# A change to a kernel

A Trainium2 kernel in raw Bass. Each change is traced through the code before it is run; then its result is given, and at the end why.

## The inputs

From the reference program:

~~~python
kernel_name = 'mk_adj_ffn_d1_adj_r2_4711d5'
~~~

The reference program's inputs, by name, type and shape:

~~~text
x: float32 [8, 1024, 128]
adj: float32 [8, 1024, 1024]
L0_gnn_W1: float32 [5, 128, 256]
L0_gnn_b1: float32 [5, 256]
L0_gnn_W2: float32 [5, 256, 128]
L0_gnn_b2: float32 [5, 128]
L0_gnn_fusion_w: float32 [5]
L0_ffn_Wr: float32 [128, 8]
L0_ffn_br: float32 [8]
L0_ffn_ln_g: float32 [8, 128]
L0_ffn_ln_b: float32 [8, 128]
L0_ffn_W1: float32 [8, 128, 512]
L0_ffn_b1: float32 [8, 512]
L0_ffn_W2: float32 [8, 512, 128]
L0_ffn_b2: float32 [8, 128]
~~~

## The kernel

This version passes the check below. Parts that the changes do not touch are left out, as marked.

~~~python
from contextlib import ExitStack
import numpy as np
import concourse.bass as bass
import concourse.mybir as mybir
ALU = mybir.AluOpType
ACT = mybir.ActivationFunctionType
F32 = mybir.dt.float32
F16 = mybir.dt.float16
BF16 = mybir.dt.bfloat16
I32 = mybir.dt.int32
U32 = mybir.dt.uint32
AX_X = mybir.AxisListType.X
P = 128
GROUPS = [list(range(25)), [0, 1, 2, 3, 4, 5, 6, 7, 8], [0, 9, 10, 11, 12, 13, 14],
          [6, 7, 8, 12, 13, 14], [3, 4, 5, 9, 10, 11]]
NODES = 25
SLOT = 32
# ... lines 18 to 21 left out
HALVES = 2
UNIT = HALVES * P
UNROLL = 6
SX = 11
# ... lines 26 to 36 left out
def build(nc, x, adj, gW1, gb1, gW2, gb2, fusion, Wr, br, ln_g, ln_b, W1, b1, W2, b2,
          both_in, member_in, out):
    B, S, D = x.shape
    E, _, H = W1.shape
    NG, _, GH = gW1.shape
# ... lines 42 to 44 left out
    HC = H // P
    GC = GH // P
    NU = units_bound(N, E)
    NIT = NU // UNROLL
    CAP = N + UNIT
    HSPLIT = (HC - 1) * UNIT
    HALF = B * SLOT // P
    BPH = P // SLOT
    K = NG * HALF
    NS = S // P
    LAST = NS - 1
    def tile_of(g):
        return (g + 1) % NS
    x_tiles = x.rearrange("b (j p) d -> j p b d", p=P)
# ... lines 59 to 62 left out
    with ExitStack() as ctx:
        def sb(name, shape, dt=F32):
            return ctx.enter_context(nc.sbuf_tensor(name, shape, dt))
        def sem(name):
            return ctx.enter_context(nc.semaphore(name))
        bank = [ctx.enter_context(nc.psum_tensor(f"bank{i}", [P, 512], F32)) for i in range(8)]
        res = sb("res", [P, NS, B, D])
        rows = sb("rows", [P, NS, B, W_ROW])
        parts = rows[:, :, :, 0:D].bitcast(F16)
# ... lines 72 to 81 stand in the diff
        ones = sb("ones", [P, P])
        ones16 = sb("ones16", [P, P], BF16)
        tri = sb("tri", [P, P], BF16)
        e_less = sb("e_less", [P, E])
        e_start = sb("e_start", [P, E])
        unit_no = sb("unit_no", [1, NU])
        delta = sb("delta", [P, 2 * B])
        stage = sb("stage", [P, P])
        cols = sb("cols", [P, 64])
        w1f = sb("w1f", [P, E * H])
        w2f = sb("w2f", [P, E * H])
# ... lines 93 to 100 left out
        wr_sb = sb("wr_sb", [P, E])
        br_b = sb("br_b", [P, E])
        b2rep = sb("b2rep", [P, D])
        logit = sb("logit", [P, B, E])
        eq = sb("eq", [P, B, E])
        best = sb("best", [P, B])
        top = sb("top", [P, 2, T])
        oh = sb("oh", [P, NS, B, 2, E])
        onehot = sb("onehot", [P, NS, B, E], BF16)
        count = sb("count", [P, E])
# ... lines 111 to 116 left out
        goh = sb("goh", [P, NS, B, E])
# ... lines 118 to 124 left out
        gx = sb("gx", [P, HALF, D])
        gsmall = sb("gsmall", [P, 64])
        gmean, gvar, grstd, gtmp = (gsmall[:, 2 * i:2 * i + 2] for i in range(4))
        gdeg, gdinv, gzero, gsafe = (gsmall[:, 10 + 10 * i:20 + 10 * i] for i in range(4))
        gstats = sb("gstats", [P, HALF, 6])
        fus = sb("fus", [P, NG])
        member = sb("member", [P, NG])
        gsc = sb("gsc", [P, 4])
        gb2r = sb("gb2r", [1, NG * D])
        gadd = sb("gadd", [NODES, B, D])
        SHARED = 8716
        shared = sb("shared", [P, SHARED])
        def carver(limit):
            at = [0]
            def take(n):
                at[0] += n
                assert at[0] <= limit
                return shared[:, at[0] - n:at[0]]
            return take
        take = carver(SHARED)
        gW1s = take(NG * GH)
        gW2s = take(NG * GC * D)
# ... lines 147 to 150 left out
        gboth = take(NG * P)
        gZ = take(HALF * P)
# ... lines 153 to 158 stand in the diff
        bT = take(2 * UNIT).bitcast(F16).rearrange("p (k w) -> p k w", k=2)
        hf = take(2 * HC * UNIT).rearrange("p (k h) -> p k h", k=2)
        hp = take(3 * HC * UNIT).bitcast(F16).rearrange("p (k a h) -> p k a h", k=3, a=2)
        kept = sb("kept", [P, NB, HALVES], U32)
        ob = take(NB * UNIT).rearrange("p (k a d) -> p k a d", k=NB, a=HALVES)
# ... lines 164 to 170 stand in the diff
        gadj_in = sem("gadj_in")
        gw_in = sem("gw_in")
        small_in = sem("small_in")
        w1_in = sem("w1_in")
        w2_in = sem("w2_in")
        b2_in = sem("b2_in")
# ... lines 177 to 179 left out
        consts = sem("consts")
        filled = sem("filled")
        v = sem("v")
        dve_stage = sem("dve_stage")
        fus_max = sem("fus_max")
        fus_exp = sem("fus_exp")
        gsqrt_in = sem("gsqrt_in")
# ... lines 187 to 196 left out
        go_done = sem("go_done")
# ... lines 198 to 213 stand in the diff
        rank_done = sem("rank_done")
# ... lines 215 to 219 left out
        total_done = sem("total_done")
# ... lines 221 to 226 stand in the diff
        wmax_T = sem("wmax_T")
# ... lines 228 to 232 left out
        blk_in = [sem(f"blk_in{k}") for k in range(NB)]
        blk_T = [sem(f"blk_T{k}") for k in range(NB)]
        ids_kept = [sem(f"ids_kept{k}") for k in range(NB)]
        bT_ready = [sem(f"bT_ready{k}") for k in range(NB)]
        up_done = [sem(f"up_done{k}") for k in range(NB)]
        gelu_done = [sem(f"gelu_done{k}") for k in range(NB)]
        hi_done = [sem(f"hi_done{k}") for k in range(NB)]
# ... lines 240 to 245 left out
        stored = [sem(f"stored{k}") for k in range(NB)]
        b2x_ready = sem("b2x_ready")
        GT_done = sem("GT_done")
        GT_ready = sem("GT_ready")
        bias_sum = sem("bias_sum")
        bias_added = sem("bias_added")
# ... lines 252 to 273 left out
        def at_end(k, lag, by=1, less=0):
            return by * (NIT + 1 + (k - lag) // UNROLL) - less
# ... lines 276 to 297 stand in the diff
            sp.wait_ge(gout_ready, 1)
            for b in range(B):
                p0 = SLOT * (b % BPH)
                sp.dma_start(gadd[:, b, :], gout[p0:p0 + NODES, b // BPH, :]).then_inc(gadd_in, 16)
            sp.wait_ge(table_ready, 1)
# ... lines 303 to 306 left out
            for i in range(2):
                sp.wait_ge(sent_first[i], 16 * T // 2)
            sp.wait_ge(sent_second, 16 * T)
            sp.wait_ge(padded, 16 * (E + 1))
            def load(u, k, done):
                row = sp.value_load(unit_row[0:1, bass.ds(u, 1)], min_val=0, max_val=E * CAP)
                if done(k, UNROLL) is not None:
                    sp.wait_ge(blk_T[k], done(k, UNROLL))
                    sp.wait_ge(ids_kept[k], done(k, UNROLL))
# ... lines 316 to 318 left out
            for k in range(NB):
                sp.wait_ge(stored[k], 16 * HALVES * NIT)
            for g in range(NS):
                if g >= YB:
                    sp.wait_ge(summed, g - YB + 1)
                for h in range(2):
                    b0, b1_ = h * B // 2, (h + 1) * B // 2
                    sp.dma_start(yb[:, g % YB, b0:b1_, :], picked_tiles[tile_of(g)][:, b0:b1_, :]).then_inc(y_in[g % YB], 16)
        @block.gpsimd
        def _(po):
# ... lines 329 to 384 left out
            def store(k, lag, done):
# ... lines 386 to 389 left out
                for a in range(HALVES):
                    po.indirect_dma_start(picked, bass.IndirectOffsetOnAxis(ap=kept[:, n, a:a + 1], axis=0),
                                          ob[:, n, a, :], None, bounds_check=2 * N - 1,
                                          oob_is_err=False).then_inc(stored[n], 16)
# ... lines 394 to 398 left out
            for lag in (3, 2, 1):
# ... lines 400 to 422 stand in the diff
                    act.activation(grstd, gtmp, ACT.Sqrt).then_inc(gsqrt_out, 1)
                else:
                    act.activation(gdinv, gsafe, ACT.Sqrt).then_inc(gsqrt_out, 1)
            def gnn_hidden():
                act.wait_ge(cols_ready, 1)
                for n in range(NG * GC):
                    if n % 2 == 0:
                        act.wait_ge(h1_done, n // 2 + 1)
# ... lines 431 to 454 stand in the diff
                    ins = act.activation(w1f[:, e * H:(e + 1) * H], w1f[:, e * H:(e + 1) * H], ACT.Copy,
                                         scale=cols[:, 32 + e:33 + e])
                ins.then_inc(folded, 1)
            def weight_parts():
                act.wait_ge(scales_ready, 1)
                for dst, src, s in ((w1p, w1f, 0), (w2p, w2f, 3)):
# ... lines 461 to 486 stand in the diff
                                       min_val=0, max_val=(E - 1) * HC, skip_runtime_bounds_check_because=TABLE_MIN)
# ... lines 488 to 490 left out
                for c in range(HC):
                    ins = act.activation(hf[:, k % 2, c * UNIT:(c + 1) * UNIT],
                                         bank[2 * (k % 2) + c // 2][:, (c % 2) * UNIT:(c % 2 + 1) * UNIT], ACT.Gelu,
                                         bias=b1T[:, bass.ds(first + c, 1)], scale=scl[:, 2:3])
                ins.then_inc(gelu_done[k], 1)
# ... lines 496 to 501 left out
            for g in range(NS):
                act.wait_ge(summed, g + 1)
                act.dma_start(out_tiles[tile_of(g)], res[:, g]).then_inc(out_sent, 16)
            act.wait_ge(out_sent, 16 * NS)
# ... lines 506 to 515 stand in the diff
                ins.then_inc(s, 1)
                ve.wait_ge(s, told[s.name])
            def newton(r, y, tmp):
                after(ve.tensor_tensor(tmp, r, r, ALU.mult))
# ... lines 520 to 528 stand in the diff
                after(ve.tensor_tensor(var_, var_, tmp_, ALU.add))
                tell(ve.reciprocal(tmp_, var_), need_sqrt)
            tell(ve.memset(stage[:, :], 0.0), dve_stage)
# ... lines 532 to 537 stand in the diff
                return a.rearrange("p (k o) -> p k o", o=1).to_broadcast([P, n, P])
            gA3 = gA.rearrange("p (k m) -> p k m", k=K)
            def gnn_moments():
                ve.wait_ge(gx_in, 16 * B)
# ... lines 542 to 552 stand in the diff
                after(ins)
                for h in range(HALF):
                    ins = ve.tensor_tensor(gA4[:, h], gZ[:, h * P:(h + 1) * P].rearrange("p (o m) -> p o m", o=1).to_broadcast([P, NG, P]),
# ... lines 556 to 567 left out
            def gnn_scale():
                ve.wait_ge(gsqrt_out, 2)
                newton(gdinv, gdeg, gsafe)
                after(ve.tensor_scalar(gzero, gzero, -1.0, 1.0, ALU.mult, ALU.add))
                after(ve.tensor_tensor(gdinv, gdinv, gzero, ALU.mult))
                tell(ve.tensor_tensor(gA3, gA3, spread(gdinv, K), ALU.mult), gA_ready)
# ... lines 574 to 580 left out
            def gnn_inputs():
                xa4 = xaT.rearrange("p (g h m) -> p g h m", g=NG, h=HALF)
# ... lines 583 to 588 stand in the diff
                    n = min(4, K - 4 * q)
                    ve.wait_ge(s2_done, q + 1)
                    ve.tensor_copy(gS2[:, 4 * q * P:(4 * q + n) * P], bank[q][:, 0:n * P]).then_inc(s2_ready, 1)
            def gnn_out(k):
                return bank[3 + k // 4][:, (k % 4) * P:(k % 4 + 1) * P] if k < 8 else bank[2][:, 256 + (k - 8) * P:256 + (k - 7) * P]
            def gnn_mix():
                ve.wait_ge(fus_exp, 1)
                after(ve.reciprocal(gsc[:, 2:3], gsc[:, 1:2]))
                after(ve.scalar_tensor_tensor(fus[:, :], fus[:, :], gsc[:, 2:3], member[:, :], ALU.mult, ALU.mult))
                for k in range(K):
                    if k % 4 == 0:
                        ve.wait_ge(go_done, k // 4 + 1)
                    ins = ve.tensor_scalar(gF[:, k * P:(k + 1) * P], gnn_out(k), 0.0,
# ... lines 602 to 605 left out
            def gnn_add():
# ... lines 607 to 666 stand in the diff
                after(ve.tensor_tensor(place[:, :, :], bank[7][:, 0:B * E].rearrange("p (t e) -> p t e", e=E),
                                       along(e_start[:, :]), ALU.add))
                after(ve.tensor_tensor(chosen[:, :, :, :], oh[:, g],
                                       place[:, :, :].rearrange("p t (o e) -> p t o e", o=1).to_broadcast([P, B, 2, E]), ALU.mult))
                after(ve.tensor_reduce(posf[:, :, :], chosen[:, :, :, :], AX_X, ALU.add))
# ... lines 672 to 678 stand in the diff
                tell(ve.tensor_reduce(wmax[:, 2:3], w2f[:, :], AX_X, ALU.max, apply_absolute_value=True), wmax_ready)
            def weight_top():
                ve.wait_ge(wmax_T, 1)
                after(ve.tensor_reduce(wdiag[:, 4:5], bank[1][0:4, 0:P], AX_X, ALU.max))
                tell(ve.tensor_scalar(wdiag[:, 0:4], ident[0:4, 0:4], wdiag[:, 4:5], None, ALU.mult), wdiag_ready)
# ... lines 684 to 694 left out
            def weight_rest():
                for i, (dst, src, s) in enumerate(((w1p, w1f, 0), (w2p, w2f, 3))):
                    ve.wait_ge(whi_ready, i + 1)
                    to = dst[:, :].rearrange("p (n a d) -> p n a d", a=2, d=P)
# ... lines 699 to 748 stand in the diff
            ve.tensor_tensor(ct_i[0:1, 1, :], bank[2][0:1, 0:E], e_start[0:1, :], ALU.add)
# ... lines 750 to 777 left out
            for i in range(2):
                ins = ve.tensor_tensor(oh[:, :, :, i, :], oh[:, :, :, i, :], gated(i), ALU.mult)
            after(ins)
            after(ve.tensor_tensor(goh[:, :, :, :], oh[:, :, :, 0, :], oh[:, :, :, 1, :], ALU.add))
            after(ve.tensor_scalar(gate[:, 0:2, :], gate[:, 0:2, :], scl[:, 4:5], None, ALU.mult))
            def turn(k, done):
                n = slot(k, -1)
                if done(k, 1) is not None:
                    ve.wait_ge(up_done[slot(k, 1)], done(k, 1))
# ... lines 787 to 826 left out
            for lag in (3, 2, 1):
                output_first(0, lag, at_end)
# ... lines 829 to 835 stand in the diff
                                  delta[:, :].rearrange("p (t o) -> p t o", o=1).to_broadcast([P, 2 * B, D]), ALU.mult), b2x_ready)
            for r in range(NS // 2):
                ve.wait_ge(GT_done, r + 1)
                tell(ve.tensor_copy(GT[:, :], bank[4][:, 0:P]), GT_ready)
                for q in range(4):
                    ve.wait_ge(bias_sum, 4 * r + q + 1)
                    to = res[:, 2 * r + q // 2, (q % 2) * 4:(q % 2) * 4 + 4, :]
                    tell(ve.tensor_tensor(to, to, bank[q][:, :].rearrange("p (t d) -> p t d", d=D), ALU.add), bias_added)
            for g in range(NS):
                ve.wait_ge(y_in[g % YB], 32 * (g // YB + 1))
                for i in range(2):
                    for b in range(B):
                        n = g * B + b
                        ins = ve.scalar_tensor_tensor(res[:, g, b, :], yb[:, g % YB, b, i * D:(i + 1) * D],
# ... lines 850 to 852 left out
                ins.then_inc(summed, 1)
        @block.tensor
        def _(pe):
            def gnn_turn():
                pe.wait_ge(gA_ready, 1)
                for k in range(K):
                    mm = pe.transpose(bank[k // 4][:, (k % 4) * P:(k % 4 + 1) * P], gA[:, k * P:(k + 1) * P], ident[:, :])
                    if k % 4 == 3 or k == K - 1:
                        mm.then_inc(gT_done, 1)
# ... lines 862 to 868 left out
            def gnn_hidden():
                pe.wait_ge(xaT_ready, 2 * HALF)
                for n in range(NG * GC):
                    g = n // GC
                    mm = pe.matmul(bank[n // 2][:, (n % 2) * 256:(n % 2) * 256 + HALF * P], gW1s[:, n * P:(n + 1) * P],
                                   xaT[:, g * HALF * P:(g + 1) * HALF * P], start=True, stop=True)
                    if n % 2:
                        mm.then_inc(h1_done, 1)
            def gnn_second():
                pe.wait_ge(h1_act, NG * GC)
                for k in range(K):
# ... lines 880 to 884 left out
                    if k % 4 == 3 or k == K - 1:
                        mm.then_inc(s2_done, 1)
            def gnn_out(k):
                return bank[3 + k // 4][:, (k % 4) * P:(k % 4 + 1) * P] if k < 8 else bank[2][:, 256 + (k - 8) * P:256 + (k - 7) * P]
            def gnn_last():
                pe.wait_ge(s2_ready, 3)
                for k in range(K):
                    pe.matmul(gnn_out(k), gNT[:, k * P:(k + 1) * P], gS2[:, k * P:(k + 1) * P], start=True, stop=False)
# ... lines 893 to 908 stand in the diff
                    pe.wait_ge(logit_read, g)
                for b in range(B):
                    mm = pe.matmul(bank[6][:, b * E:(b + 1) * E], xtT[:, b * P:(b + 1) * P], wr_sb[:, :],
                                   start=True, stop=True)
                mm.then_inc(logit_done, 1)
            def ranks(g):
                pe.wait_ge(onehot_ready, g + 1)
                pe.matmul(bank[7][:, 0:B * E], tri[:, :], onehot[:, g], start=True, stop=False)
                for b in range(B - 1):
                    n = B - 1 - b
                    pe.matmul(bank[7][:, (b + 1) * E:B * E], ones16[:, :],
                              onehot[:, g, b:b + 1, :].to_broadcast([P, n, E]), start=False, stop=False)
                pe.matmul(bank[7][:, 0:B * E], ones16[:, :],
                          counted[:, g:g + 1, :].to_broadcast([P, B, E]), start=False, stop=True).then_inc(rank_done, 1)
            def folded_bias():
                pe.wait_ge(w1_in, 16)
                pe.wait_ge(cols_ready, 1)
                for n in range(E * HC):
                    e = n // HC
                    mm = pe.matmul(bank[0][:, n:n + 1], w1f[:, n * P:(n + 1) * P], cols[:, 40 + e:41 + e],
                                   start=True, stop=True)
                mm.then_inc(bias_done, 1)
            def weight_top():
                pe.wait_ge(wmax_ready, 1)
                pe.transpose(bank[1][0:4, 0:P], wmax[:, :], ident[:, :]).then_inc(wmax_T, 1)
                pe.wait_ge(wdiag_ready, 1)
# ... lines 935 to 963 stand in the diff
            def turn_rows(n, loaded):
                pe.wait_ge(blk_in[n], loaded)
                for part in range(2):
                    for a in range(HALVES):
                        w = a * W_ROW + part * D // 2
                        o = (part * HALVES + a) * P // 2
                        mm = pe.transpose(bank[6 + n % 2][:, o:o + P // 2].bitcast(F16),
                                          blk[:, n, w:w + D // 2].bitcast(F16), ident16[:, :])
                mm.then_inc(blk_T[n], 1)
# ... lines 973 to 1024 left out
                    held[k + 1] = where(u + 1)
            unit_loop(pe, units)
            for lag in (2, 1):
                down(0, lag, at_end, held[UNROLL - lag])
            pe.wait_ge(b2x_ready, 1)
            for r in range(NS // 2):
                if r >= 1:
                    pe.wait_ge(GT_ready, r)
                pe.transpose(bank[4][:, 0:P], goh[:, 2 * r:2 * r + 2].rearrange("p g t e -> p (g t e)"),
                             ident[:, :]).then_inc(GT_done, 1)
                pe.wait_ge(GT_ready, r + 1)
                for q in range(4):
                    if r >= 1:
                        pe.wait_ge(bias_added, 4 * (r - 1) + q + 1)
                    pe.matmul(bank[q][:, :], GT[:, :], b2x[:, 4 * q:4 * q + 4, :], start=True, stop=True
                              ).then_inc(bias_sum, 1)
_INS = ['x', 'adj', 'L0_gnn_W1', 'L0_gnn_b1', 'L0_gnn_W2', 'L0_gnn_b2', 'L0_gnn_fusion_w', 'L0_ffn_Wr',
        'L0_ffn_br', 'L0_ffn_ln_g', 'L0_ffn_ln_b', 'L0_ffn_W1', 'L0_ffn_b1', 'L0_ffn_W2', 'L0_ffn_b2']
def kernel(**inputs):
    import numpy as _np
# ... lines 1045 to 1056 left out
~~~

## The check

Each version is built for the chip and then run in the instruction-level simulator with its race detector on. The run must end, and the outputs must be finite and agree with the reference within bounds. A version can fail by a data race, a semaphore race, a deadlock, NaN or inf, wrong values, a read of memory that it has not written, or a refusal by the build. The simulator fills memory that was never written with NaN and refuses most reads of bytes that still belong to an earlier tile.

## Change 1, to the kernel above

~~~diff
--- before.py
+++ after.py
@@ -72,10 +72,9 @@
         hi_part, lo_part = parts[:, :, :, 0:D], parts[:, :, :, D:2 * D]
         ids = rows[:, :, :, W_ID:W_ID + 1].bitcast(I32)
         xt = sb("xt", [P, 2, B, D])
-        xn = sb("xn", [P, B, D])
         xtT = sb("xtT", [P, B * P])
         stats = sb("stats", [P, 2, B, 6])
-        norm = sb("norm", [P, 4, 5, B])
+        norm = sb("norm", [P, 2, 5, 2, B])
         fill = sb("fill", [P, HALVES * W_ROW])
         ident = sb("ident", [P, P])
         ident16 = sb("ident16", [P, P], F16)
@@ -153,6 +152,10 @@
         gS2 = gA
         gF = xaT
         gout = take(HALF * D).rearrange("p (h d) -> p h d", h=HALF)
+        xn_second = take(B * D).rearrange("p (b d) -> p b d", b=B)
+        xn = [sb("xn_first", [P, B, D])[:, :, :], xn_second]
+        take = carver(SHARED)
+        b2x = take(2 * B * D).rearrange("p (t d) -> p t d", t=2 * B)
         take = carver(SHARED)
         NB = UNROLL
         blk = take(NB * HALVES * W_ROW).rearrange("p (k w) -> p k w", k=NB)
@@ -164,7 +167,6 @@
         YB = 3
         take = carver(SHARED)
         yb = take(YB * B * 2 * D).rearrange("p (k b w) -> p k b w", k=YB, b=B)
-        b2x = take(2 * B * D).rearrange("p (t d) -> p t d", t=2 * B)
         GT = sb("GT", [P, P])
         x_in = [sem(f"x_in{i}") for i in range(NS)]
         gx_in = sem("gx_in")
@@ -198,16 +200,15 @@
         gout_ready = sem("gout_ready")
         stage_T = sem("stage_T")
         cols_ready = sem("cols_ready")
-        sqrt1_in = sem("sqrt1_in")
-        sqrt1_out = sem("sqrt1_out")
-        sqrt2_in = sem("sqrt2_in")
-        sqrt2_out = sem("sqrt2_out")
+        sqrt_in = sem("sqrt_in")
+        sqrt_out = sem("sqrt_out")
+        norm_ready = sem("norm_ready")
         xt_ready = sem("xt_ready")
+        hi_ready = sem("hi_ready")
         xtT_done = sem("xtT_done")
         xtT_ready = sem("xtT_ready")
         logit_done = sem("logit_done")
         logit_read = sem("logit_read")
-        norm2_ready = sem("norm2_ready")
         xn_ready = sem("xn_ready")
         split_x = sem("split_x")
         onehot_ready = sem("onehot_ready")
@@ -221,6 +222,7 @@
         table_ready = sem("table_ready")
         gates_in = sem("gates_in")
         gates_exp = sem("gates_exp")
+        gelu_table = sem("gelu_table")
         bias_done = sem("bias_done")
         folded = sem("folded")
         wmax_ready = sem("wmax_ready")
@@ -276,22 +278,23 @@
         @block.sync
         def _(sp):
             sp.dma_start(res[:, 0], x_tiles[tile_of(0)]).then_inc(x_in[0], 16)
+            sp.dma_start(res[:, 1], x_tiles[tile_of(1)]).then_inc(x_in[1], 16)
             sp.wait_ge(zeroed, 2)
-            for b in range(B):
-                p0 = SLOT * (b % BPH)
-                sp.dma_start(gx[p0:p0 + NODES, b // BPH, :], x[b, 0:NODES, :]).then_inc(gx_in, 16)
+            for h in range(HALF):
+                for j in range(BPH):
+                    sp.dma_start(gx[SLOT * j:SLOT * j + NODES, h, :], x[h * BPH + j, 0:NODES, :]).then_inc(gx_in, 16)
+            sp.dma_start(res[:, 2], x_tiles[tile_of(2)]).then_inc(x_in[2], 16)
             for b in range(B):
                 p0 = SLOT * (b % BPH)
                 c0 = (b // BPH) * P + p0
                 sp.dma_start(gZ[p0:p0 + NODES, c0:c0 + NODES], adj[b, 0:NODES, 0:NODES]).then_inc(gadj_in, 16)
-            for g in range(1, NS):
+            for g in range(3, NS):
                 sp.dma_start(res[:, g], x_tiles[tile_of(g)]).then_inc(x_in[g], 16)
             sp.dma_start(w1f[:, :].rearrange("p (e h) -> p e h", e=E), W1.rearrange("e d h -> d e h")).then_inc(w1_in, 16)
-            for e in range(E):
-                sp.dma_start(w2f[:, e * H:(e + 1) * H].rearrange("p (c d) -> p c d", c=HC),
-                             W2[e].rearrange("(c p) d -> p c d", p=P)).then_inc(w2_in, 16)
-            for i in range(P // E):
-                sp.dma_start(b2rep[i * E:(i + 1) * E, :], b2).then_inc(b2_in, 16)
+            for e in range(0, E, 2):
+                sp.dma_start(w2f[:, e * H:(e + 2) * H].rearrange("p (n d) -> p n d", d=D),
+                             W2[e:e + 2].rearrange("e (c p) d -> p (e c) d", p=P)).then_inc(w2_in, 16)
+            sp.dma_start(b2rep[:, :], b2.rearrange("(o e) d -> o e d", o=1).to_broadcast([P // E, E, D])).then_inc(b2_in, 16)
             sp.wait_ge(filled, 2)
             sp.dma_start(pool[E * CAP:E * CAP + UNIT, :].rearrange("(p a) w -> p (a w)", p=P), fill[:, :]
                          ).then_inc(padded, 16)
@@ -400,23 +403,22 @@
                 store(0, lag, at_end)
         @block.scalar
         def _(act):
+            act.dma_start(wr_sb[:, :], Wr).then_inc(small_in, 16)
+            act.dma_start(br_b[:, :], br.rearrange("(o e) -> o e", o=1).to_broadcast([P, E])).then_inc(small_in, 16)
             act.wait_ge(dve_stage, 1)
             act.dma_start(stage[0:E * HC, :], b1.rearrange("e (c h) -> (e c) h", h=P)).then_inc(small_in, 16)
             act.dma_start(stage[32:32 + E, :], ln_g).then_inc(small_in, 16)
             act.dma_start(stage[40:40 + E, :], ln_b).then_inc(small_in, 16)
             act.dma_start(stage[48:48 + NG * GC, :], gb1.rearrange("g (c h) -> (g c) h", h=P)).then_inc(small_in, 16)
-            act.dma_start(wr_sb[:, :], Wr).then_inc(small_in, 16)
-            act.dma_start(br_b[:, :], br.rearrange("(o e) -> o e", o=1).to_broadcast([P, E])).then_inc(small_in, 16)
+            act.dma_start(gboth, both_in).then_inc(gw_in, 16)
             act.dma_start(fus[:, :], fusion.rearrange("(o g) -> o g", o=1).to_broadcast([P, NG])).then_inc(gw_in, 16)
             act.dma_start(member[:, :], member_in).then_inc(gw_in, 16)
-            act.dma_start(gboth, both_in).then_inc(gw_in, 16)
             act.dma_start(gW1s.rearrange("p (g h) -> p g h", g=NG), gW1.rearrange("g d h -> d g h")).then_inc(gw_in, 16)
-            for g in range(NG):
-                act.dma_start(gW2s[:, g * GC * D:(g + 1) * GC * D].rearrange("p (c d) -> p c d", c=GC),
-                              gW2[g].rearrange("(c p) d -> p c d", p=P)).then_inc(gw_in, 16)
+            act.dma_start(gW2s.rearrange("p (n d) -> p n d", d=D), gW2.rearrange("g (c p) d -> p (g c) d", p=P)).then_inc(gw_in, 16)
             act.dma_start(gb2r[:, :], gb2.rearrange("(o g) d -> o (g d)", o=1)).then_inc(gw_in, 16)
-            act.wait_ge(fus_max, 1)
-            act.activation(fus[:, :], fus[:, :], ACT.Exp, bias=gsc[:, 0:1], accum_out=gsc[:, 1:2]).then_inc(fus_exp, 1)
+            def fusion_exp():
+                act.wait_ge(fus_max, 1)
+                act.activation(fus[:, :], fus[:, :], ACT.Exp, bias=gsc[:, 0:1], accum_out=gsc[:, 1:2]).then_inc(fus_exp, 1)
             def gnn_root(n):
                 act.wait_ge(gsqrt_in, n + 1)
                 if n == 0:
@@ -431,24 +433,31 @@
                     act.activation(h1T[:, n * HALF * P:(n + 1) * HALF * P],
                                    bank[n // 2][:, (n % 2) * 256:(n % 2) * 256 + HALF * P],
                                    ACT.Relu, bias=cols[:, 48 + n:49 + n]).then_inc(h1_act, 1)
-            def root1(g):
-                act.wait_ge(sqrt1_in, g + 1)
-                act.activation(norm[:, g % 2, 2, :], norm[:, g % 2, 3, :], ACT.Sqrt).then_inc(sqrt1_out, 1)
-            def root2(g):
-                act.wait_ge(sqrt2_in, g + 1)
-                act.activation(norm[:, 2 + g % 2, 2, :], norm[:, 2 + g % 2, 3, :], ACT.Sqrt).then_inc(sqrt2_out, 1)
-            def copy_tokens(g):
-                for h in range(2):
-                    act.wait_ge(xtT_done, 2 * g + h + 1)
-                    if g >= 1 and h == 0:
-                        act.wait_ge(logit_done, g)
-                    act.activation(xtT[:, h * 512:(h + 1) * 512], bank[5][:, :], ACT.Copy).then_inc(xtT_ready, 1)
-            def normalise(g):
-                act.wait_ge(norm2_ready, g + 1)
+            def root(n):
+                act.wait_ge(sqrt_in, n + 1)
+                act.activation(norm[:, n % 2, 2], norm[:, n % 2, 3], ACT.Sqrt).then_inc(sqrt_out, 1)
+            def first_norm(g):
+                act.wait_ge(norm_ready, g + 1)
                 for b in range(B):
-                    ins = act.activation(xn[:, b, :], xt[:, g % 2, b, :], ACT.Identity,
-                                         bias=norm[:, 2 + g % 2, 4, b:b + 1], scale=norm[:, 2 + g % 2, 2, b:b + 1])
+                    act.activation(xt[:, g % 2, b, :], res[:, g, b, :], ACT.Identity,
+                                   bias=norm[:, g % 2, 4, 0, b:b + 1], scale=norm[:, g % 2, 2, 0, b:b + 1]
+                                   ).then_inc(xt_ready, 1)
+            def copy_tokens(g, h):
+                act.wait_ge(xtT_done, 2 * g + h + 1)
+                if g >= 1 and h == 0:
+                    act.wait_ge(logit_done, g)
+                act.activation(xtT[:, h * 512:(h + 1) * 512], bank[5][:, :], ACT.Copy).then_inc(xtT_ready, 1)
+            def second_norm(g):
+                act.wait_ge(norm_ready, g + 2)
+                if g >= 2:
+                    act.wait_ge(split_x, g - 1)
+                for b in range(B):
+                    ins = act.activation(xn[g % 2][:, b, :], xt[:, g % 2, b, :], ACT.Identity,
+                                         bias=norm[:, (g + 1) % 2, 4, 1, b:b + 1], scale=norm[:, (g + 1) % 2, 2, 1, b:b + 1])
                 ins.then_inc(xn_ready, 1)
+            def first_part(g):
+                act.wait_ge(xn_ready, g + 1)
+                act.activation(hi_part[:, g], xn[g % 2], ACT.Copy, scale=float(2 ** SX)).then_inc(hi_ready, 1)
             def fold():
                 act.wait_ge(bias_done, 1)
                 for e in range(E):
@@ -461,26 +470,33 @@
                     to = dst[:, :].rearrange("p (n a d) -> p n a d", a=2, d=P)[:, :, 0, :]
                     act.activation(to, src[:, :].rearrange("p (n d) -> p n d", d=P), ACT.Copy,
                                    scale=scl[:, s:s + 1]).then_inc(whi_ready, 1)
-            for n in range(NS + 3):
+            for n in range(NS + 2):
                 if n == 1:
                     gnn_root(0)
-                if n == 1:
+                if 1 <= n < NS + 1:
+                    first_norm(n - 1)
+                if 2 <= n:
+                    second_norm(n - 2)
+                if 1 <= n < NS + 1:
+                    copy_tokens(n - 1, 0)
+                if 2 <= n:
+                    first_part(n - 2)
+                if 1 <= n < NS + 1:
+                    copy_tokens(n - 1, 1)
+                if n < NS + 1:
+                    root(n)
+                if n == 2:
                     gnn_root(1)
-                if 2 <= n < NS + 2:
-                    normalise(n - 2)
                 if n == 3:
+                    fusion_exp()
+                if n == 4:
                     gnn_hidden()
-                if n == 5:
+                if n == 6:
                     fold()
-                if 1 <= n < NS + 1:
-                    root2(n - 1)
-                if n < NS:
-                    root1(n)
-                if 1 <= n < NS + 1:
-                    copy_tokens(n - 1)
             weight_parts()
             act.wait_ge(gates_in, 1)
             act.activation(gate[:, 2, :], gate[:, 2, :], ACT.Exp).then_inc(gates_exp, 1)
+            act.activation(gsc[:, 3:4], gsc[:, 0:1], ACT.Gelu).then_inc(gelu_table, 1)
             act.wait_ge(table_ready, 1)
             def gelus(u, k, done):
                 first = nc.values_load(unit_b[0:1, bass.ds(u, 1)], engines=[mybir.EngineType.Activation],
@@ -506,10 +522,13 @@
         @block.vector
         def _(ve):
             made = [0]
-            def after(ins):
+            def after(ins, meanwhile=None):
                 made[0] += 1
                 ins.then_inc(v, 1)
-                ve.wait_ge(v, made[0])
+                count = made[0]
+                if meanwhile is not None:
+                    meanwhile()
+                ve.wait_ge(v, count)
             told = {}
             def tell(ins, s):
                 told[s.name] = told.get(s.name, 0) + 1
@@ -520,9 +539,9 @@
                 after(ve.scalar_tensor_tensor(tmp, tmp, -0.5, y, ALU.mult, ALU.mult))
                 after(ve.scalar_tensor_tensor(r, tmp, 1.5, r, ALU.add, ALU.mult))
             def moments(st, mean_, var_, tmp_, need_sqrt):
-                ve.tensor_tensor(mean_, st[:, :, 1], st[:, :, 4], ALU.add)
-                ve.tensor_tensor(tmp_, st[:, :, 1], st[:, :, 4], ALU.subtract)
-                after(ve.tensor_tensor(var_, st[:, :, 2], st[:, :, 5], ALU.add))
+                ve.tensor_tensor(mean_, st(1), st(4), ALU.add)
+                ve.tensor_tensor(tmp_, st(1), st(4), ALU.subtract)
+                after(ve.tensor_tensor(var_, st(2), st(5), ALU.add))
                 ve.tensor_scalar(mean_, mean_, 0.5, None, ALU.mult)
                 ve.tensor_scalar(var_, var_, 1.0 / D, EPS, ALU.mult, ALU.add)
                 after(ve.scalar_tensor_tensor(tmp_, tmp_, 0.25, tmp_, ALU.mult, ALU.mult))
@@ -532,6 +551,7 @@
             ve.memset(gx[:, :, :], 0.0).then_inc(zeroed, 1)
             ve.memset(gZ, 0.0).then_inc(zeroed, 1)
             ve.memset(ones[:, :], 1.0)
+            ve.memset(stats[:, :, :, :], 0.0)
             ve.memset(wmax[:, :], 0.0)
             after(ve.memset(counted[:, 0, :], 0.0))
             def spread(a, n):
@@ -542,11 +562,11 @@
                 for h in range(HALF):
                     ins = ve.bn_stats(gstats[:, h, :], gx[:, h, :])
                 after(ins)
-                moments(gstats[:, :, :], gmean, gvar, gtmp, gsqrt_in)
+                moments(lambda i: gstats[:, :, i], gmean, gvar, gtmp, gsqrt_in)
             def gnn_degrees():
                 ve.wait_ge(gadj_in, 16 * B)
                 ve.wait_ge(consts, 5)
-                ve.wait_ge(gw_in, 16 * (5 + NG))
+                ve.wait_ge(gw_in, 16 * 6)
                 gA4 = gA.rearrange("p (h g m) -> p h g m", h=HALF, g=NG)
                 for h in range(HALF):
                     ins = ve.tensor_tensor(gZ[:, h * P:(h + 1) * P], gZ[:, h * P:(h + 1) * P], ident[:, :], ALU.add)
@@ -583,6 +603,7 @@
                 for h in range(HALF):
                     ve.wait_ge(xa_done, h + 1)
                     ve.tensor_copy(xa4[:, 0:4, h, :], bank[3 + h][:, :].rearrange("p (g m) -> p g m", g=4)).then_inc(xaT_ready, 1)
+                for h in range(HALF):
                     ve.tensor_copy(xa4[:, 4, h, :], bank[2][:, 256 + h * P:256 + (h + 1) * P]).then_inc(xaT_ready, 1)
             def gnn_support():
                 for q in range(3):
@@ -607,60 +628,43 @@
                 ve.wait_ge(gadd_in, 16 * B)
                 ve.wait_ge(x_in[LAST], 16)
                 after(ve.tensor_tensor(res[0:NODES, LAST], res[0:NODES, LAST], gadd[:, :, :], ALU.add))
-            def norm_of(g, second):
-                return [norm[:, 2 * second + g % 2, i, :] for i in range(5)]
-            def first_moments(g):
-                ve.wait_ge(x_in[g], 16)
-                for b in range(B):
-                    ins = ve.bn_stats(stats[:, 0, b, :], res[:, g, b, :])
-                after(ins)
-                mean, var, rstd, tmp, _ = norm_of(g, 0)
-                moments(stats[:, 0], mean, var, tmp, sqrt1_in)
-            def first_norm(g):
-                mean, var, rstd, tmp, _ = norm_of(g, 0)
-                ve.wait_ge(sqrt1_out, g + 1)
+            def stats_first(g, b):
+                if b == 0:
+                    ve.wait_ge(x_in[g], 16)
+                return ve.bn_stats(stats[:, 0, b, :], res[:, g, b, :])
+            def stats_second(g, b):
+                ve.wait_ge(xt_ready, B * g + b + 1)
+                return ve.bn_stats(stats[:, 1, b, :], xt[:, g % 2, b, :])
+            def both_moments(n):
+                mean, var, _, tmp = (norm[:, n % 2, i] for i in range(4))
+                moments(lambda i: stats[:, :, :, i], mean, var, tmp, sqrt_in)
+            def both_norms(n):
+                mean, var, rstd, tmp, shift = (norm[:, n % 2, i] for i in range(5))
+                ve.wait_ge(sqrt_out, n + 1)
                 newton(rstd, var, tmp)
-                if g >= 2:
-                    ve.wait_ge(xtT_done, 2 * (g - 1))
-                    ve.wait_ge(xn_ready, g - 1)
-                for b in range(B):
-                    ins = ve.tensor_scalar(xt[:, g % 2, b, :], res[:, g, b, :], mean[:, b:b + 1], rstd[:, b:b + 1],
-                                           ALU.subtract, ALU.mult)
-                tell(ins, xt_ready)
-                for b in range(B):
-                    ins = ve.bn_stats(stats[:, 1, b, :], xt[:, g % 2, b, :])
-                after(ins)
-                mean, var, rstd, tmp, _ = norm_of(g, 1)
-                moments(stats[:, 1], mean, var, tmp, sqrt2_in)
-            def second_norm(g):
-                mean, var, rstd, tmp, shift = norm_of(g, 1)
-                ve.wait_ge(sqrt2_out, g + 1)
-                newton(rstd, var, tmp)
-                after(ve.tensor_scalar(rstd, rstd, float(2 ** SX), None, ALU.mult))
-                tell(ve.scalar_tensor_tensor(shift, mean, -1.0, rstd, ALU.mult, ALU.mult), norm2_ready)
-            def token_parts(g):
-                ve.wait_ge(xn_ready, g + 1)
-                after(ve.tensor_copy(hi_part[:, g], xn[:, :, :]))
-                tell(ve.tensor_tensor(lo_part[:, g], xn[:, :, :], hi_part[:, g], ALU.subtract), split_x)
+                tell(ve.scalar_tensor_tensor(shift, mean, -1.0, rstd, ALU.mult, ALU.mult), norm_ready)
+            def second_part(g):
+                ve.wait_ge(hi_ready, g + 1)
+                tell(ve.scalar_tensor_tensor(lo_part[:, g], xn[g % 2], float(2 ** SX), hi_part[:, g], ALU.mult, ALU.subtract), split_x)
             def over(a):
                 return a.rearrange("p (t o) -> p t o", o=1).to_broadcast([P, B, E])
             def along(a):
                 return a.rearrange("p (o e) -> p o e", o=1).to_broadcast([P, B, E])
-            def route(g):
+            def route(g, stat):
                 ve.wait_ge(logit_done, g + 1)
                 tell(ve.tensor_tensor(logit[:, :, :], bank[6][:, 0:B * E].rearrange("p (t e) -> p t e", e=E),
                                       along(br_b[:, :]), ALU.add), logit_read)
                 for i in range(2):
                     t = top[:, i, g * B:(g + 1) * B]
-                    after(ve.tensor_reduce(t, logit[:, :, :], AX_X, ALU.max))
-                    after(ve.tensor_tensor(eq[:, :, :], logit[:, :, :], over(t), ALU.is_equal))
-                    after(ve.scalar_tensor_tensor(eq[:, :, :], eq[:, :, :], -float(2 * E), along(e_less[:, :]), ALU.mult, ALU.add))
-                    after(ve.tensor_reduce(best[:, :], eq[:, :, :], AX_X, ALU.min))
-                    after(ve.tensor_tensor(oh[:, g, :, i, :], eq[:, :, :], over(best[:, :]), ALU.is_equal))
+                    after(ve.tensor_reduce(t, logit[:, :, :], AX_X, ALU.max), stat)
+                    after(ve.tensor_tensor(eq[:, :, :], logit[:, :, :], over(t), ALU.is_equal), stat)
+                    after(ve.scalar_tensor_tensor(eq[:, :, :], eq[:, :, :], -float(2 * E), along(e_less[:, :]), ALU.mult, ALU.add), stat)
+                    after(ve.tensor_reduce(best[:, :], eq[:, :, :], AX_X, ALU.min), stat)
+                    after(ve.tensor_tensor(oh[:, g, :, i, :], eq[:, :, :], over(best[:, :]), ALU.is_equal), stat)
                     if i == 0:
-                        after(ve.scalar_tensor_tensor(logit[:, :, :], oh[:, g, :, 0, :], -3.0e38, logit[:, :, :], ALU.mult, ALU.add))
-                after(ve.tensor_tensor(onehot[:, g], oh[:, g, :, 0, :], oh[:, g, :, 1, :], ALU.add))
-                after(ve.tensor_reduce(count[:, :], onehot[:, g].rearrange("p t e -> p e t"), AX_X, ALU.add))
+                        after(ve.scalar_tensor_tensor(logit[:, :, :], oh[:, g, :, 0, :], -3.0e38, logit[:, :, :], ALU.mult, ALU.add), stat)
+                after(ve.tensor_tensor(onehot[:, g], oh[:, g, :, 0, :], oh[:, g, :, 1, :], ALU.add), stat)
+                after(ve.tensor_reduce(count[:, :], onehot[:, g].rearrange("p t e -> p e t"), AX_X, ALU.add), stat)
                 tell(ve.tensor_tensor(counted[:, g + 1, :], counted[:, g, :], count[:, :], ALU.add), onehot_ready)
             def places(g):
                 ve.wait_ge(rank_done, g + 1)
@@ -672,7 +676,7 @@
                 tell(ve.tensor_copy(pos[:, g], posf[:, :, :]), pos_ready)
             def weight_maxima():
                 ve.wait_ge(folded, 1)
-                ve.wait_ge(w2_in, 16 * E)
+                ve.wait_ge(w2_in, 16 * E // 2)
                 after(ve.tensor_tensor(b1T[:, :], bank[0][:, 0:E * HC], cols[:, 0:E * HC], ALU.add))
                 ve.tensor_reduce(wmax[:, 0:1], w1f[:, :], AX_X, ALU.max, apply_absolute_value=True)
                 ve.tensor_reduce(wmax[:, 1:2], b1T[:, :], AX_X, ALU.max, apply_absolute_value=True)
@@ -699,50 +703,61 @@
                     ve.scalar_tensor_tensor(to[:, :, 1, :], src[:, :].rearrange("p (n d) -> p n d", d=P), scl[:, s:s + 1],
                                             to[:, :, 0, :], ALU.mult, ALU.subtract).then_inc(weights_ready, 1)
             def fusion_max():
-                ve.wait_ge(gw_in, 16 * (5 + NG))
+                ve.wait_ge(gw_in, 16 * 6)
                 after(ve.tensor_reduce(gsc[:, 0:1], fus[:, :], AX_X, ALU.max))
                 tell(ve.tensor_scalar(gsc[:, 0:1], gsc[:, 0:1], -1.0, None, ALU.mult), fus_max)
             def take_columns():
                 ve.wait_ge(stage_T, 1)
                 tell(ve.tensor_copy(cols[:, 0:64], bank[4][:, 0:64]), cols_ready)
-            fusion_max()
             ve.wait_ge(ranks_consts, 5)
-            for n in range(NS + 3):
+            for n in range(NS + 2):
+                if n == LAST:
+                    gnn_add()
+                if n >= 1:
+                    both_norms(n - 1)
+                left = [(stats_first, n, b) for b in range(B if n < NS else 0)]
+                left += [(stats_second, n - 1, b) for b in range(B if 1 <= n < NS + 1 else 0)]
+                def stat():
+                    if left:
+                        f, g, b = left.pop(0)
+                        return f(g, b)
+                if n >= 3:
+                    route(n - 3, stat)
+                ins = None
+                while left:
+                    ins = stat()
+                if ins is not None:
+                    after(ins)
+                if n < NS + 1:
+                    both_moments(n)
                 if n == 0:
                     gnn_moments()
-                if n == 1:
+                if n == 2:
                     gnn_degrees()
-                if 3 <= n:
-                    token_parts(n - 3)
-                if 2 <= n < NS + 2:
-                    route(n - 2)
-                if n == 1:
-                    gnn_scale()
+                if n == 3:
                     take_columns()
-                if n == 2:
                     gnn_transposed()
-                if n == 3:
-                    gnn_inputs()
-                if n == 4:
-                    gnn_support()
-                if n == NS - 1:
-                    gnn_add()
-                if 2 <= n < NS + 2:
-                    second_norm(n - 2)
-                if n == 5:
+                    fusion_max()
+                if n == 6:
                     gnn_mix()
                 if n == NS:
                     weight_maxima()
+                if n >= 3:
+                    second_part(n - 3)
+                    places(n - 3)
+                if n == 2:
+                    gnn_scale()
+                if n == 3:
+                    gnn_inputs()
+                if n == 5:
+                    gnn_support()
+                if n == NS:
+                    weight_top()
                 if n == NS + 1:
                     weight_scales()
-                if 2 <= n < NS + 2:
-                    places(n - 2)
-                if n == NS:
-                    weight_top()
-                if 1 <= n < NS + 1:
-                    first_norm(n - 1)
-                if n < NS:
-                    first_moments(n)
+            route(LAST, None)
+            second_part(LAST)
+            places(LAST)
             total, units_f, upto, one_row = (ct[0:1, i, :] for i in range(4))
             ve.wait_ge(filled, 3)
             ve.wait_ge(total_done, 1)
@@ -829,7 +844,7 @@
                 output_second(0, lag, at_end)
                 if lag == 3:
                     second_parts(0, 1, at_end)
-            ve.wait_ge(b2_in, 16 * (P // E))
+            ve.wait_ge(b2_in, 16)
             for k in range(NB):
                 ve.wait_ge(stored[k], 16 * HALVES * NIT)
             tell(ve.tensor_tensor(b2x, b2rep[:, :].rearrange("p (o d) -> p o d", o=1).to_broadcast([P, 2 * B, D]),
@@ -893,16 +908,13 @@
                     mm = pe.matmul(gnn_out(k), ones[0:1, :], gb2r[0:1, (k % NG) * D:(k % NG + 1) * D], start=False, stop=True)
                     if k % 4 == 3 or k == K - 1:
                         mm.then_inc(go_done, 1)
-            def turn_tokens(g):
-                pe.wait_ge(xt_ready, g + 1)
-                if g >= 1:
-                    pe.wait_ge(xtT_ready, 2 * g)
-                for b in range(B):
-                    if b == 4:
-                        pe.wait_ge(xtT_ready, 2 * g + 1)
+            def turn_tokens(g, h):
+                if 2 * g + h > 0:
+                    pe.wait_ge(xtT_ready, 2 * g + h)
+                for b in range(h * B // 2, (h + 1) * B // 2):
+                    pe.wait_ge(xt_ready, B * g + b + 1)
                     mm = pe.transpose(bank[5][:, (b % 4) * P:(b % 4 + 1) * P], xt[:, g % 2, b, :], ident[:, :])
-                    if b % 4 == 3:
-                        mm.then_inc(xtT_done, 1)
+                mm.then_inc(xtT_done, 1)
             def logits(g):
                 pe.wait_ge(xtT_ready, 2 * g + 2)
                 if g >= 1:
@@ -935,29 +947,34 @@
                 pe.matmul(bank[1][:, P:P + 4], ones[0:4, :], wdiag[:, 0:4], start=True, stop=True).then_inc(wtop_done, 1)
             pe.wait_ge(consts, 5)
             pe.wait_ge(ranks_consts, 5)
-            pe.wait_ge(small_in, 16 * 6)
-            pe.wait_ge(dve_stage, 1)
-            pe.transpose(bank[4][:, 0:P], stage[:, :], ident[:, :]).then_inc(stage_T, 1)
-            pe.wait_ge(gw_in, 16 * (5 + NG))
-            for n in range(NS + 2):
+            for n in range(NS + 3):
+                if n == 3:
+                    gnn_turn()
+                if n == 4:
+                    gnn_hidden()
+                if n == 6:
+                    gnn_last()
+                if 2 <= n < NS + 2:
+                    logits(n - 2)
+                if 1 <= n < NS + 1:
+                    turn_tokens(n - 1, 0)
                 if n == 1:
-                    gnn_turn()
-                if n == 2:
+                    pe.wait_ge(small_in, 16 * 6)
+                    pe.wait_ge(dve_stage, 1)
+                    pe.transpose(bank[4][:, 0:P], stage[:, :], ident[:, :]).then_inc(stage_T, 1)
+                if n >= 3:
+                    ranks(n - 3)
+                if 1 <= n < NS + 1:
+                    turn_tokens(n - 1, 1)
+                if n == 3:
+                    pe.wait_ge(gw_in, 16 * 6)
                     gnn_first()
-                if 2 <= n:
-                    ranks(n - 2)
-                if n == 3:
-                    gnn_hidden()
+                if n == 5:
                     gnn_second()
-                if n == 4:
-                    gnn_last()
-                if n == 5:
+                if n == 6:
                     folded_bias()
                 if n == NS:
                     weight_top()
-                if 1 <= n < NS + 1:
-                    turn_tokens(n - 1)
-                    logits(n - 1)
             pe.matmul(bank[2][:, 0:E], ones16[:, :], counted[:, NS, :], start=True, stop=True).then_inc(total_done, 1)
             pe.wait_ge(table_ready, 1)
             pe.wait_ge(weights_ready, 2)
~~~

### Trace

**1. Hunks in order.**
- `xn` leaves its own buffer, and `norm` becomes `[P,2,5,2,B]`.
- The carving hunk adds `xn_second` after `gout`. It also gives `b2x` a fresh `carver(SHARED)` of its own.
- The next hunk drops the `b2x` take that followed `yb`.
- Semaphores: `sqrt_in`, `sqrt_out`, `norm_ready`, `hi_ready` and `gelu_table` replace the paired ones.
- Sync DMAs: order changes, `w2f` loads in pairs, and `b2rep` loads in one DMA.
- Scalar: DMA order changes, `fusion_exp` is deferred, and `first_norm`, `second_norm` and `first_part` are added with a new loop.
- Vector: `after` takes `meanwhile`, `moments` takes a lambda, `stats` gets a memset, the `xa4` loop splits, and `route` interleaves statistics.
- Tensor: `turn_tokens(g, h)` works by half, and the loop is reordered over banks 0 to 7.

**2. Sizes.** `goh` folds two tiles of B*E into 128 columns, so B*E = 64. `bank[q]` holds 4 rows of D = 128, which gives B = 8 and E = 8. HALF = 2 and K = 10. `NS = S // P` is 1024 // 128 = 8, with LAST = 7, so the GNN add follows the mix at n = 6.

**3. DMA counts.** `gw_in` gets gboth, fus, member, gW1s, gW2s and gb2r: 6, matching `16 * 6`. `small_in` gets Wr, br, b1, ln_g, ln_b and gb1: 6, which PE awaits. `w2_in` gets 4 increments of 16 = 64, and `16 * E // 2` is 64. `b2_in` gets 16. The `b2rep` source is `[16, 8, 128]` against a `[128, 128]` destination. The element counts agree, but whether the builder takes unequal ranks is not settled by a printed line.

**4. Does the norm pipeline deadlock?**
- n = 0: vector runs `both_moments(0)`, so sqrt_in = 1, and scalar `root(0)` gives sqrt_out = 1.
- n = 1: `both_norms(0)` gives norm_ready = 1. Scalar `gnn_root(0)` needs gsqrt_in 1, told at vector n = 0. `first_norm(0)` raises xt_ready to 8, which feeds `stats_second(0, b)` and `turn_tokens(0, h)`.
- n = 3: `route(0)` needs logit_done 1, from PE n = 2. `second_part(0)` needs hi_ready 1, from scalar n = 2. `places(0)` needs `ranks(0)`, at PE n = 3, before `gnn_first`.
- n = 9: `second_norm(7)` needs norm_ready 9, from `both_norms(8)`, which needs `root(8)` at scalar n = 8. That is present, as `if n < NS + 1` admits 8.

Every wait has its producer earlier.

**5. GNN waits.** PE `gnn_turn` at n = 3 follows `gnn_scale` at vector n = 2. `gnn_hidden` at PE n = 4 needs xaT_ready 4, from vector n = 3. `gnn_second` at n = 5 needs h1_act 10, from scalar n = 4. `gnn_last` at n = 6 needs s2_ready 3, from vector n = 5. `gnn_mix` at n = 6 precedes `gnn_add` at the top of n = 7. `weight_top` on PE n = 8 waits for wmax_ready, told before vector's `second_part(5)`. No cycle appears.

**6. Is `xt` overwritten early?** `first_norm(2)` rewrites slot 0. Scalar has already passed `xtT_done` 2 in `copy_tokens(0, 1)`, and its own `second_norm(0)` was confirmed by `act.wait_ge(xn_ready, g + 1)`. Vector's statistics of tile 0 precede norm_ready 3. Ordered. For `xn[g % 2]`, `act.wait_ge(split_x, g - 1)` protects the slot from g = 2 on.

**7. PSUM.** Bank 5: `turn_tokens` waits `xtT_ready >= 2g+h`, so each half is copied before the next write. Bank 6: `logits(g)` waits `logit_read, g`. Bank 7: `places(g-1)` precedes `route(g)`'s onehot_ready on vector. Bank 2: the split `xa4` loop reads columns 256 and up only after xa_done 2. Bank 4: `take_columns` precedes `gnn_transposed`; the gate inside `gnn_first` is left out.

**8. Statistics.** At n = 0 the second half of `stats` would be unwritten, but `ve.memset(stats[:, :, :, :], 0.0)` fills it. At n = 8 all 8 statistics issue inside `route`'s 13 `after` calls, so `ins` stays None; later confirmed instructions on the FIFO vector queue follow them.

**9. Does `xn_second` fit?** Printed takes give 1280+1280+640+256+256 = 3712 words; with 1024 that is 4736, leaving 3980 for lines 147 to 150, which are not shown. The `assert at[0] <= limit` guards this. If it fits, only `ob`, or the tail of `hp`, comes to lie on these words, long after `second_part(LAST)`.

**10. Where is `b2x` now?** `take = carver(SHARED)` followed by `b2x = take(2 * B * D)` puts it at words 0 to 2047. Later another `take = carver(SHARED)` gives `yb = take(YB * B * 2 * D)`, words 0 to 6143. `yb[:, 0]` takes 8*256 = 2048 words: 0 to 2047. The two ranges coincide exactly. Before, one carver put `b2x` at 6144 to 8191.

**11. Does anything order them?** Vector writes `b2x` after `ve.wait_ge(b2_in, 16)` and the `stored[k]` waits, then tells `b2x_ready`. Sync runs `sp.wait_ge(stored[k], 16 * HALVES * NIT)` and then, at g = 0, with no further wait because `if g >= YB` is false, issues two `sp.dma_start(yb[:, g % YB, b0:b1_, :], ...)` into slot 0. These printed lines have no wait on `b2x_ready`, `bias_sum` or `bias_added`. Both sides leave on the same `stored` values, so the DMA write and the vector write are unordered. PE then reads `b2x[:, 4*q:4*q+4, :]` in four rounds while the slot holds or receives `picked` rows. In the other direction, vector reads `yb` slot 0 after `y_in` 32, and `b2x` may already have overwritten it.

**12. Could the bias readers order it indirectly?** Sync's next wait, `summed`, starts at g = 3, after slot 0 is issued. That is too late, and the Trainium skill states that engines synchronise only through semaphores. The overlap stands.

**13. Remaining places.** `gsc[:, 3:4]` has no other printed user, and `gsc[:, 0:1]` was written by `fusion_max`. The 2^SX scale moved consistently into `first_part` and `second_part`.

**14. Weighing.** The front end should run through. The `b2x`/`yb` overlap is unordered on every schedule, so the race detector should name it before any comparison of values. Wrong values rank second, and a build refusal over the `b2rep` shapes or the carve is a small residue. The forecast is a data race in SBUF.

Verdict before the run: it fails with a data race (chance of passing: 4 in 100).

### Result

The version failed with a data race.

~~~text
RaceCondition: Single-core race (core 0)
WRITE(shared) without proper synchronization with prior op WRITE(shared) that updates y_in0 to 16, but this WRITE only waited on y_in0 >= 0. The prior op is SDMA packets on HWDGE queue of SP (qSPDynamicHW) engines 0,1,2,3,4,5,6,7,8,9,10,11,12,13,14,15 (#119 on engine 0).
Prior Instruction I-536 :  SP DMACopy wait:S[stored5]>=384 out=[dt.float32@shared_set:[[8716, 128], [256, 4], [1, 256]]] in=[dt.float32@picked_set+32768:[[256, 128], [262144, 4], [1, 256]]] queue=qSPDynamicHW mode=Copy oob_is_err=True cce_op=AluOpType.bypass single_packet=False ant_dge_precooked=True  update:S[y_in0]+=16
Current Instruction I-3430 : DVE TensorTensor wait:S[stored5]>=384 out=[dt.float32@shared_set:[[8716, 128], [1, 2048]]] in=[dt.float32@b2rep_set:[[128, 128], [0, 16], [1, 128]], dt.float32@delta_set:[[16, 128], [1, 16], [0, 128]]] op=AluOpType.mult  update:S[b2x_ready]++1
~~~

## Trying a fix

Steps 10 and 11 found it: I-536 is SP's load into `yb` slot 0, I-3430 is DVE's `b2x` write over the same `shared` words. Both wait for `stored5` >= 384; DVE waited only for `y_in0` >= 0. `b2x` needs words beyond `yb`.

~~~diff
--- before.py
+++ after.py
@@ -156,6 +156,4 @@
         xn = [sb("xn_first", [P, B, D])[:, :, :], xn_second]
         take = carver(SHARED)
-        b2x = take(2 * B * D).rearrange("p (t d) -> p t d", t=2 * B)
-        take = carver(SHARED)
         NB = UNROLL
         blk = take(NB * HALVES * W_ROW).rearrange("p (k w) -> p k w", k=NB)
@@ -168,4 +166,5 @@
         take = carver(SHARED)
         yb = take(YB * B * 2 * D).rearrange("p (k b w) -> p k b w", k=YB, b=B)
+        b2x = take(2 * B * D).rearrange("p (t d) -> p t d", t=2 * B)
         GT = sb("GT", [P, P])
         x_in = [sem(f"x_in{i}") for i in range(NS)]
~~~

With one carver, `yb` holds words 0 to 6143 and `b2x` 6144 to 8191, inside 8716, so the two writes no longer meet. `b2x` may cover words of `ob`, `hp` or `xn_second`, but its write follows every `stored` wait and the front end. The carve of `xn_second` already built. The remaining risk is a later race or wrong values in the rewritten normalisation that this race hid; a pass is much likelier. Chance of passing: 90 in 100.

The patched version passed the check.

The run confirms that separate words for `yb` and `b2x` cure the fault in the simulator; the patched version was not run on a chip. It gives up only the fresh carver for `b2x`; the rest of the change stays. "`b2x` needs words beyond `yb`" is too strong: a wait in sync for `bias_added` at 16 before the first `yb` load would also put those loads after the write and every read of `b2x`.

## Why change 1 failed

Engines are ordered only by semaphores, as the Trainium skill's page "Trainium Architecture — The Big Picture" states; a wait that two engines share orders neither after the other. Before the change, one carver kept the buffers apart, so no wait was needed.

On a chip the results could be wrong (not run): vector may replace `picked` rows that it reads later as `yb`, or the DMA may replace `b2x` before PE reads it.

The trace in hindsight. Steps 10, 11 and 12 decided it, and they hold. In step 1, "`xn` leaves its own buffer" fits only the second of the two buffers: `xn_first` is still allocated by `sb`.

The message settles the build doubts of step 14: a program was built, so the `b2rep` broadcast load of step 3 and the carve of step 9 were accepted. It also bears out B = 8 and D = 128 from step 2.

Step 9's placing of `xn_second` under `ob` or the tail of `hp` rested on left-out takes and remains a guess. The pass of the patched version, with the same front end, agrees with steps 4 to 8 in the simulator.

To carry over. When a buffer moves from one carver to another over the same shared memory, recompute its word range against every buffer live beside it, and look for semaphores that order each buffer's writes against the other buffer's reads and writes.
